# A change to a kernel

A Trainium2 kernel in raw Bass. Each change is traced through the code before it is run; then its result is given, and at the end why.

## The inputs

The reference program's inputs, by name, type and shape:

~~~text
x: float32 [8, 128, 256]
ctx_2048: float32 [8, 128, 256]
mask_BxS2_bk0: bool [8, 128]
g_xattn: float32 [4]
g_ffn: float32 [4]
L0_xattn_Wq: float32 [256, 256]
L0_xattn_Wk: float32 [256, 256]
L0_xattn_Wv: float32 [256, 256]
L0_ffn_w_gate: float32 [1024, 256]
L0_ffn_w_up: float32 [1024, 256]
L0_ffn_w_down: float32 [256, 1024]
L1_xattn_ln_w: float32 [256]
L1_xattn_ln_b: float32 [256]
L1_xattn_wq: float32 [2048, 256]
L1_xattn_wq_scale: float32 []
L1_xattn_q_in_scale: float32 [256]
L1_xattn_wqx: float32 [2048, 256]
L1_xattn_wqx_scale: float32 []
L1_xattn_qx_in_scale: float32 [256]
L1_xattn_wk: float32 [1024, 256]
L1_xattn_wk_scale: float32 []
L1_xattn_k_in_scale: float32 [256]
L1_xattn_wv: float32 [1024, 256]
L1_xattn_wv_scale: float32 []
L1_xattn_v_in_scale: float32 [256]
L1_xattn_w_kv_x: float32 [2048, 256]
L1_xattn_qln_w: float32 [128]
L1_xattn_qln_b: float32 [128]
L1_xattn_kln_w: float32 [128]
L1_xattn_kln_b: float32 [128]
L1_xattn_qxln_w: float32 [128]
L1_xattn_qxln_b: float32 [128]
L1_xattn_kxln_w: float32 [128]
L1_xattn_kxln_b: float32 [128]
L1_xattn_wproj: float32 [256, 4096]
L1_xattn_proj_w_scale: float32 []
L1_xattn_proj_in_scale: float32 []
L1_xattn_proj_smooth: float32 [4096]
L1_ffn_ln1_w: float32 [256]
L1_ffn_ln2_w: float32 [256]
L1_ffn_Wq: float32 [256, 256]
L1_ffn_Wk: float32 [256, 256]
L1_ffn_Wv: float32 [256, 256]
L1_ffn_Wo: float32 [256, 256]
L1_ffn_A: float32 [256, 16]
L1_ffn_B: float32 [16, 1024]
L1_ffn_W_in_base: float32 [1024, 256]
L1_ffn_W_up_base: float32 [1024, 256]
L1_ffn_W_down: float32 [256, 1024]
L2_xattn_Wq: float32 [256, 256]
L2_xattn_bq: float32 [256]
L2_xattn_Wkv: float32 [256, 512]
L2_xattn_bkv: float32 [512]
L2_xattn_Wp: float32 [256, 256]
L2_xattn_bp: float32 [256]
L2_ffn_gate_w: float32 [256, 8]
L2_ffn_w1: float32 [8, 256, 128]
L2_ffn_b1: float32 [8, 128]
L2_ffn_w2: float32 [8, 128, 256]
L2_ffn_b2: float32 [8, 256]
L2_ffn_shared_w1: float32 [256, 256]
L2_ffn_shared_b1: float32 [256]
L2_ffn_shared_w2: float32 [256, 256]
L2_ffn_shared_b2: float32 [256]
L3_ffn_SU_ug: float32 [256]
L3_ffn_SU_dp: float32 [1024]
L3_ffn_Wscale_ug: float32 [2048]
L3_ffn_Wscale_dp: float32 [256]
L3_ffn_W_up: float32 [1024, 256]
L3_ffn_W_gate: float32 [1024, 256]
L3_ffn_W_down: float32 [256, 1024]
~~~

## The kernel

This version passes the check below. Parts that the changes do not touch are left out, as marked.

~~~python
from contextlib import ExitStack
import concourse.bass as bass
from concourse import mybir
ALU = mybir.AluOpType
ACT = mybir.ActivationFunctionType
AX = mybir.AxisListType
F32 = mybir.dt.float32
BF16 = mybir.dt.bfloat16
U8 = mybir.dt.uint8
U16 = mybir.dt.uint16
P = 128
NB = 8
D = 256
KC = D // P
G = 2
STEPS = NB // G
FF = 1024
FC = FF // P
MAGIC = 1.5 * 2.0 ** 23
NEG = -1.0e30
class Flag:
    def __init__(self, sem, per=1):
        self.sem, self.per, self.base = sem, per, 0
    def at(self, i, g, k=0):
        return self.nth(i, G * k + g)
    def nth(self, i, n):
        return i * (G * self.per) + (self.base + n + 1)
class StepFlag(Flag):
    def at(self, i, k=0):
        return i * self.per + (self.base + k + 1)
class Chain:
    def __init__(self, eng, sem):
        self.eng, self.sem, self.n = eng, sem, 0
    def link(self, ins):
        ins.then_inc(self.sem, 1)
        self.n += 1
        self.eng.wait_ge(self.sem, self.n)
# ... lines 38 to 48 left out
def program(nc, t, out, layers=8):
    with ExitStack() as ctx:
        def sb(name, shape, dt=F32):
            return ctx.enter_context(nc.sbuf_tensor(name, shape, dt))
        def sem(name):
            return ctx.enter_context(nc.semaphore(name))
        def flag(name, per=1):
            return Flag(sem(name), per)
        def step_flag(name, per=1):
            return StepFlag(sem(name), per)
        X = sb("X", [P, NB, D])
# ... lines 60 to 64 left out
        small = sb("small", [P, G, 96])
        eps5 = sb("eps5", [P, 1])
        minus_half = sb("minus_half", [P, 96])
        ident = sb("ident", [P, P])
# ... lines 69 to 74 left out
        ctxT = sb("ctxT", [P, G, KC, P])
        PS = ctx.enter_context(nc.psum_tensor("PS", [P, NB, 512], F32))
        def bank(g, n):
            return PS[:, 4 * g + n, :]
# ... lines 79 to 83 left out
        def view(tile, at, *shape, dt=F32):
            n = 1
            for s in shape:
                n *= s
            words = n * (2 if dt in (BF16, U16) else 4) // 4
            v = tile[:, at:at + words]
            if dt != F32:
                v = v.bitcast(dt)
            names = ["a", "b", "c", "d", "e"][:len(shape)]
            if len(shape) > 1:
                v = v.rearrange(f"p ({' '.join(names)}) -> p {' '.join(names)}", **dict(zip(names, shape)))
            return v, at + words
# ... lines 96 to 104 left out
        ctx_read = [sem(f"ctx_read{g}") for g in range(G)]
        ctx_base = [0]
        def ctx_loaded(eng, i, g):
            eng.wait_ge(ctx_in[g], i * 16 + 16 * (ctx_base[0] + 1))
# ... lines 109 to 113 left out
        x_done = flag("x_done")
# ... lines 115 to 118 left out
        def norm_vector(dve, ch, i, again=None):
# ... lines 120 to 123 left out
            for g in range(G):
                b = i * G + g
                dve.wait_ge(rstd_ready.sem, rstd_ready.at(i, g))
                normed = nc.vector.tensor_scalar(xn[:, g, :], X[:, b, :], moments[:, g, 0:1], rstd[:, g, :],
# ... lines 128 to 131 left out
                else:
                    normed.then_inc(xn_ready.sem, 1)
        def norm_gpsimd(pool, ch, i):
            for g in range(G):
                pool.wait_ge(stats_ready.sem, stats_ready.at(i, g))
                ch.link(nc.gpsimd.tensor_tensor(rstd[:, g, :], moments[:, g, 1:2], eps5[:], ALU.add))
                nc.gpsimd.tensor_tensor(rstd[:, g, :], rstd[:, g, :], minus_half[:, 0:1],
                                        ALU.pow).then_inc(rstd_ready.sem, 1)
# ... lines 140 to 145 left out
        def norm_scalar(act, i):
            for g in range(G):
                act.wait_ge(xnT_done.sem, xnT_done.at(i, g))
                nc.scalar.copy(xT[:, :, g, :], bank(g, 0)[:, 0:D].rearrange("p (k t) -> p k t", k=KC)).then_inc(xT_ready.sem, 1)
        def rsqrt_vector(ch, x, n):
            y, z = root[:, 0, 0:n], root[:, 1, 0:n]
            i32 = mybir.dt.int32
            ch.link(nc.vector.tensor_single_scalar(y.bitcast(i32), x.bitcast(i32), 1, ALU.arith_shift_right))
            ch.link(nc.vector.tensor_scalar(y.bitcast(i32), y.bitcast(i32), -1.0, float(0x5F3759DF), ALU.mult, ALU.add))
            for step in range(3):
                ch.link(nc.vector.scalar_tensor_tensor(z, y, -0.5, y, ALU.mult, ALU.mult))
                ch.link(nc.vector.tensor_tensor(z, z, x, ALU.mult))
                ch.link(nc.vector.scalar_tensor_tensor(y, z, 1.5, y, ALU.add, ALU.mult))
            return y
# ... lines 160 to 170 left out
        HA, DA = 32, 8
        TA = HA // 4
        wA_q, n_ = view(early, 0, KC, D)
        wA_kv, n_ = view(early, n_, KC, 2 * D)
# ... lines 175 to 199 left out
        def ctx_sync(sp, i):
            for g in range(G):
                sp.wait_ge(ctx_read[g], i + (ctx_base[0] + 1))
                sp.dma_start(ctxT[:, g], t["ctxT"][:, :, i * G + g, :]).then_inc(ctx_in[g], 16)
        def A_tensor(pe, i):
            norm_tensor(pe, i)
            for g in range(G):
# ... lines 207 to 211 left out
                last.then_inc(ctx_read[g], 1)
# ... lines 213 to 224 left out
            def weigh(r):
                g, half = divmod(r, 2)
                for j in range(4):
                    pe.wait_ge(A_exp.sem, A_exp.nth(i, 4 * r + j))
                    for m in range(4):
                        h = 4 * half + m + TA * j
                        last = nc.tensor.matmul(bank(1, g)[:, (DA + 1) * h:(DA + 1) * (h + 1)], A_[r % 2]["p"][:, j, m, :],
                                                A_[g]["v1"][:, h, :], start=True, stop=True)
                last.then_inc(A_pv.sem, 1)
            for r in range(4):
                g, half = divmod(r, 2)
# ... lines 236 to 238 left out
                for j in range(4):
                    if r:
                        pe.wait_ge(A_exp.sem, A_exp.nth(i, 4 * r - 4 + j))
# ... lines 242 to 244 left out
                        last = nc.tensor.matmul(bank(0, j)[:, m * P:(m + 1) * P], A_[g]["kT"][rows, tt, :],
                                                A_[g]["qT"][rows, tt, :], start=True, stop=True)
# ... lines 247 to 250 left out
        def A_scalar(act, ch, i):
            norm_scalar(act, i)
            for g in range(G):
                act.wait_ge(A_qkv.sem, A_qkv.at(i, g))
                nc.scalar.activation(A_[g]["sq"][:, 0, :], bank(g, 1)[:, 0:D], ACT.Square)
                nc.scalar.activation(A_[g]["sq"][:, 1, :], bank(g, 2)[:, 0:D], ACT.Square).then_inc(A_sq.sem, 1)
            for n, name in enumerate(("qT", "kT")):
                for g in range(G):
                    act.wait_ge(A_turned.sem, A_turned.at(i, g, 2 * n))
                    nc.scalar.copy(A_[g][name][:, 0:4, :].rearrange("p a b -> p (a b)"), bank(g, 2 * n)).then_inc(A_turned_act.sem, 1)
            for r in range(4):
                if r >= 2:
                    act.wait_ge(A_pv.sem, A_pv.nth(i, r - 2))
                for j in range(4):
                    act.wait_ge(A_scores.sem, A_scores.nth(i, 4 * r + j))
                    nc.scalar.activation(A_[r % 2]["p"][:, j].rearrange("p a b -> p (a b)"), bank(0, j), ACT.Exp,
                                         scale=DA ** -0.5).then_inc(A_exp.sem, 1)
        def A_gpsimd(pool, ch, i):
            norm_gpsimd(pool, ch, i)
        def A_vector(dve, ch, i):
# ... lines 271 to 275 left out
                ch.link(nc.vector.tensor_reduce(small[:, g, 0:2 * HA], A_[g]["sq"].rearrange("p a (h d) -> p (a h) d", d=DA), AX.X, ALU.add))
# ... lines 277 to 288 left out
            for g in range(G):
                b = i * G + g
                dve.wait_ge(A_pv.sem, A_pv.nth(i, 2 * g + 1))
# ... lines 292 to 298 left out
        def add_to_x(dve, ch, b, res, scale):
            nc.vector.scalar_tensor_tensor(X[:, b, :], res, scale, X[:, b, :], ALU.mult, ALU.add).then_inc(x_done.sem, 1)
        SUB.append((ctx_sync, A_tensor, A_scalar, A_gpsimd, A_vector))
        WPROJ = 16384
        n_ = WPROJ
# ... lines 304 to 309 left out
        n_ = 1536
# ... lines 311 to 362 left out
        def B_tensor(pe, i):
# ... lines 364 to 375 left out
            for g in range(G):
                pe.wait_ge(B_qT.sem, B_qT.at(i, g))
                for w, at in ((0, 2), (1, 0)):
                    for n in range(2):
                        for k in range(KC):
                            last = nc.tensor.matmul(bank(g, at + n), B_[g]["qT"][:, k, :], qB[w][:, k, n * 512:(n + 1) * 512],
                                                    start=k == 0, stop=k == KC - 1)
                last.then_inc(B_gateup.sem, 1)
            for g in range(G):
                pe.wait_ge(B_h.sem, B_h.at(i, g))
                for a in range(FC):
                    last = nc.tensor.transpose(banks(g, 2)[:, a * P:(a + 1) * P], B_[g]["h2"][:, a * P:(a + 1) * P], ident[:])
# ... lines 388 to 404 left out
        def B_scalar(act, ch, i):
            norm_scalar(act, i)
            for g in range(G):
                act.wait_ge(B_qturned.sem, B_qturned.at(i, g))
                nc.scalar.copy(B_[g]["qT"].rearrange("p a b -> p (a b)"), bank(g, 0)[:, 0:P].bitcast(BF16)).then_inc(B_qT.sem, 1)
            for g in range(G):
                act.wait_ge(B_gateup.sem, B_gateup.at(i, g))
                nc.scalar.activation(B_[g]["silu"], banks(g, 2), ACT.Silu, scale=small[:, g, 4:5]).then_inc(B_silu.sem, 1)
            for g in range(G):
                act.wait_ge(B_hturned.sem, B_hturned.at(i, g))
                nc.scalar.copy(B_[g]["hT"].rearrange("p a b -> p (a b)"), banks(g, 2)).then_inc(B_hT.sem, 1)
            for g in range(G):
                act.wait_ge(B_hqturned.sem, B_hqturned.at(i, g))
                nc.scalar.copy(B_[g]["hqT"].rearrange("p a b -> p (a b)"), bank(g, 2).bitcast(BF16)).then_inc(B_hqT.sem, 1)
        def B_gpsimd(pool, ch, i):
            norm_gpsimd(pool, ch, i)
        def quantize(ch, g, src, scaled, whole, norm, done, at, scales):
            s = small[:, g, at:at + 1]
            r = small[:, g, at + 1:at + 2]
            ch.link(nc.vector.tensor_reduce(s, src, AX.X, ALU.max, apply_absolute_value=True))
            ch.link(nc.vector.tensor_scalar(s, s, norm, 1e-5, ALU.mult, ALU.max))
            ch.link(nc.vector.reciprocal(r, s))
            ch.link(nc.vector.tensor_scalar(r, r, 127.0 * norm, None, ALU.mult))
            ch.link(nc.vector.tensor_scalar(scaled, src, r, MAGIC, ALU.mult, ALU.add))
            scales()
            nc.vector.tensor_scalar(whole, scaled, MAGIC, 127.0, ALU.subtract, ALU.min).then_inc(done, 1)
        def B_vector(dve, ch, i):
# ... lines 432 to 439 left out
            for g in range(G):
# ... lines 441 to 443 left out
                for s in (4, 2, 1):
                    a = h.rearrange("p (o two s) -> p o two s", two=2, s=s * P)
                    b = h2.rearrange("p (o two s) -> p o two s", two=2, s=s * P)
                    add = nc.vector.tensor_tensor(b[:, :, 0, :], a[:, :, 0, :], a[:, :, 1, :], ALU.add)
# ... lines 448 to 457 left out
                    ch.link(nc.vector.tensor_scalar(small[:, g, 11:12], small[:, g, 10:11], gates[:, 1, 0:1], None, ALU.mult))
                quantize(ch, g, banks(g, 0), B_[g]["h"], B_[g]["hq"], 1.0 / 32, B_hq.sem, 8, scales)
            for g in range(G):
                dve.wait_ge(B_down.sem, B_down.at(i, g))
                add_to_x(dve, ch, i * G + g, bank(g, 3)[:, 0:D], small[:, g, 11:12])
        SUB.append((None, B_tensor, B_scalar, B_gpsimd, B_vector))
        HC, KVH, DC = 16, 8, 128
        ROUNDS = 8
        wC, n_ = {}, 0
        for name, a, w in (("q", KC, 2048), ("qx", KC, 2048), ("k", KC, 1024), ("v", KC, 1024), ("kvx", KC, 2048), ("proj", 32, D)):
            wC[name], n_ = view(late, n_, a, w)
            if name != "proj":
                LOADS[2].append((wC[name], "C_" + name))
        col = sb("C_col", [P, 52])
# ... lines 472 to 491 stand in the diff
        C_rstd2 = flag("C_rstd2")
# ... lines 493 to 501 stand in the diff
        C_p = flag("C_p", ROUNDS)
        C_pturned = flag("C_pturned", ROUNDS)
        C_pT = flag("C_pT", ROUNDS)
        C_o = flag("C_o", ROUNDS)
        C_cat = flag("C_cat", ROUNDS)
# ... lines 507 to 516 stand in the diff
            at = 0
            for name in ("q", "qx", "k", "kvx"):
                w = wC[name] if name != "kvx" else wC[name][:, :, 0:1024]
                heads = w.shape[2] // DC
                for k in range(KC):
                    v = w[:, k, :].rearrange("p (h d) -> p h d", d=DC)
                    c = centre[:, at:at + heads]
                    ch.link(nc.vector.tensor_reduce(c, v, AX.X, ALU.add))
                    ch.link(nc.vector.tensor_scalar(c, c, 1.0 / DC, None, ALU.mult))
                    ch.mark(nc.vector.tensor_tensor(v, v, c.unsqueeze(2).broadcast_to([P, heads, DC]), ALU.subtract))
                    at += heads
            nc.vector.memset(root[:, 0, :], 1.0).then_inc(C_prepared, 1)
        BEFORE[2, 4] = C_before_vector
        BEFORE[2, 1] = lambda pe, ch: pe.wait_ge(C_prepared, 1)
        def to_fp8(ch, y, m, t, out):
            ch.link(nc.vector.tensor_single_scalar(m.bitcast(U16), y.bitcast(U16), 0x7F80, ALU.bitwise_and))
            ch.link(nc.vector.tensor_scalar(m, m, 2.0 ** -6, 1.5 * 2.0 ** 20, ALU.max, ALU.mult))
            ch.link(nc.vector.tensor_tensor(t, y, m, ALU.add))
            return nc.vector.tensor_tensor(out, t, m, ALU.subtract)
        def C_vector(dve, ch, i):
# ... lines 537 to 543 left out
                                        ALU.subtract, ALU.mult).then_inc(xn_ready.sem, 1)
            for g in range(G):
                c = C_[g]
                dve.wait_ge(xT_ready.sem, xT_ready.at(i, g))
                for n in range(4):
                    for k in range(KC):
                        at = n * KC + k
                        last = nc.vector.tensor_scalar(c["t_in"][:, at * P:(at + 1) * P], xT[:, k, g, :], inv[:, at:at + 1], 448.0,
                                                       ALU.mult, ALU.min)
                ch.link(last)
                ch.link(nc.vector.tensor_scalar(c["y_in"], c["t_in"], -448.0, None, ALU.max))
                ch.link(to_fp8(ch, c["y_in"], c["m_in"], c["t_in"], c["t_in"]))
                for n in range(4):
                    for k in range(KC):
# ... lines 558 to 613 stand in the diff
                for k in range(KC):
# ... lines 615 to 716 stand in the diff
        wD = {}
        for name, a, w in (("q", KC, 512), ("k", KC, 512), ("v", KC, D), ("o", KC, D), ("a", KC, 16)):
            wD[name], n_ = view(early, n_, a, w)
            LOADS["3 attention"].append((wD[name], "D_" + name))
        wD["b"], n_ = view(early, n_, FF)
        LOADS["3 attention"].append((wD["b"][0:16, :], "D_b"))
        n_ = 0
        for name, a, w in (("in", KC, FF), ("up", KC, FF), ("down", FC, D)):
            wD[name], n_ = view(late, n_, a, w)
            LOADS[3].append((wD[name], "D_" + name))
        LATE_4 = n_
        D_col = sb("D_col", [P, 4])
        D_mask = sb("D_mask", [P, P])
        D_mask4 = sb("D_mask4", [P, 4, P], BF16)
# ... lines 731 to 733 left out
        D_ = [{} for _ in range(G)]
        for g in range(G):
            w, n_ = work[:, g, :], 0
            D_[g]["p"], n_ = view(w, n_, 16, P)
            D_[g]["pT"], n_ = view(w, n_, 16, P)
# ... lines 739 to 742 left out
        n_ = 5888
        D_oT = sb("D_oT", [P, KC, G, P])
        D_aoT, _ = view(work[:, 0, :], 0, KC, G * P)
        D_mod, _ = view(work[:, 0, :], 512, D)
        D_prod, _ = view(work[:, 0, :], 768, D)
        D_silu, _ = view(work[:, 1, :], 0, FC, D)
        D_m, _ = view(work[:, 1, :], 2048, FC, D)
# ... lines 750 to 782 left out
        def D_vector(dve, ch, i):
            def again(g):
                nc.vector.tensor_tensor_reduce(D_[g]["xb"], xn[:, g, :], xn[:, g, :], 1.0 / D, 0.0, ALU.mult, ALU.add,
# ... lines 786 to 790 left out
            for g in range(G):
                dve.wait_ge(D_scores.sem, D_scores.at(i, g))
                mx = small[:, g, 0:16]
                s = PS[:, 4 * g:4 * g + 4, :].rearrange("p j (t k) -> p (j t) k", t=4)
                ch.link(nc.vector.tensor_reduce(mx, s, AX.X, ALU.max))
                nc.vector.tensor_scalar(mx, mx, -DD ** -0.5, None, ALU.mult).then_inc(D_max.sem, 1)
            for g in range(G):
                dve.wait_ge(D_pturned.sem, D_pturned.at(i, g))
                s = PS[:, 4 * g:4 * g + 4, :].rearrange("p j x -> p (j x)")
                nc.vector.tensor_copy(D_[g]["pT"].rearrange("p a b -> p (a b)"), s).then_inc(D_pT.sem, 1)
            for g in range(G):
                dve.wait_ge(D_pv.sem, D_pv.at(i, g))
                ch.link(nc.vector.reciprocal(small[:, g, 32:48], small[:, g, 16:32]))
# ... lines 804 to 812 left out
            nc.vector.tensor_tensor(D_m.rearrange("p a b -> p (a b)"), D_silu.rearrange("p a b -> p (a b)"),
                                    PS[:, 4:8, :].rearrange("p j x -> p (j x)"), ALU.mult).then_inc(D_ms_ready.sem, 1)
# ... lines 815 to 818 left out
        def D_gpsimd(pool, ch, i):
            norm_gpsimd(pool, ch, i)
            for g in range(G):
                pool.wait_ge(D_ms.sem, D_ms.at(i, g))
                ch.link(nc.gpsimd.tensor_tensor(rstd[:, g, :], moments[:, g, 1:2], eps6[:], ALU.add))
                nc.gpsimd.tensor_tensor(rstd[:, g, :], rstd[:, g, :], minus_half[:, 0:1], ALU.pow).then_inc(D_rstd2.sem, 1)
        def D_scalar(act, ch, i):
            for g in range(G):
                act.wait_ge(xnT_done.sem, xnT_done.at(i, g))
                for m, dst in enumerate((xT, x2T)):
                    for k in range(KC):
                        last = nc.scalar.activation(dst[:, k, g, :], bank(g, 0)[:, k * P:(k + 1) * P], ACT.Copy,
                                                    scale=D_col[:, 2 * m + k:2 * m + k + 1])
                last.then_inc(xT_ready.sem, 1)
            for g in range(G):
                act.wait_ge(D_qkv.sem, D_qkv.at(i, g))
                nc.scalar.copy(D_[g]["v"], bank(g, 3)[:, 0:D])
                nc.scalar.copy(D_[g]["qk"].rearrange("p a b -> p (a b)"), banks(g, 1)).then_inc(D_qkvs.sem, 1)
            for g in range(G):
                act.wait_ge(D_max.sem, D_max.at(i, g))
                for n in range(16):
                    last = nc.scalar.activation(D_[g]["p"][:, n, :], bank(g, n // 4)[:, (n % 4) * P:(n % 4 + 1) * P], ACT.Exp,
                                                scale=DD ** -0.5, bias=small[:, g, n:n + 1], accum_out=small[:, g, 16 + n:17 + n])
                last.then_inc(D_exp.sem, 1)
            for g in range(G):
                act.wait_ge(D_oturned.sem, D_oturned.at(i, g))
                nc.scalar.copy(D_oT[:, :, g, :], bank(g, 1)[:, 0:D].rearrange("p (k t) -> p k t", k=KC)).then_inc(D_oTs.sem, 1)
            act.wait_ge(D_ao.sem, D_ao.at(i))
            nc.scalar.copy(D_aoT.rearrange("p a b -> p (a b)"), bank(0, 2)).then_inc(D_aos.sem, 1)
# ... lines 848 to 850 left out
            nc.scalar.activation(D_silu.rearrange("p a b -> p (a b)"), PS[:, 0:4, :].rearrange("p j x -> p (j x)"), ACT.Silu).then_inc(D_silus.sem, 1)
# ... lines 852 to 885 left out
                    last = nc.tensor.matmul(bank(g, 0)[:, h * DD:(h + 1) * DD], D_[g]["pT"][:, n, :], D_[g]["v"][:, h * DD:(h + 1) * DD],
                                            start=True, stop=True)
# ... lines 888 to 924 left out
        HE, DE, TE = 16, 16, 8
        ROWS = 64
        n_ = LATE_4
# ... lines 928 to 931 left out
        E_bias, n_ = view(late, n_, 4 * D)
        LOADS[4].append((E_bias, "E_bias"))
        LATE_5 = n_
        E_kT, _ = view(early, 0, TE, NB * P, dt=BF16)
        E_vs = sb("E_vs", [P, 2, D])
        E_v, _ = view(work[:, 0, :], 4096, NB, D)
        E_vq, _ = view(work[:, 1, :], 5120, NB, D, dt=BF16)
# ... lines 939 to 979 left out
        def E_before_tensor(pe, ch):
            pe.wait_ge(x_done.sem, 4 * NB)
            with pe.Fori(0, STEPS) as i:
# ... lines 983 to 987 left out
                for g in range(G):
                    pe.wait_ge(E_kstack.sem, E_kstack.at(i, g))
                    for tt in range(TE):
                        last = nc.tensor.transpose(bank(g, 1).bitcast(BF16)[:, tt * P:(tt + 1) * P],
                                                   E_[g]["stack"][:, 2 * tt:2 * tt + 2].rearrange("p a b c -> p (a b c)"), ident_b[:])
                        if tt == 0:
                            last.then_inc(ctx_read[g], 1)
# ... lines 995 to 1007 left out
        def E_before_vector(dve, ch):
# ... lines 1009 to 1032 left out
            nc.vector.tensor_reduce(vm, E_v.rearrange("p b d -> p d b"), AX.X, ALU.max, apply_absolute_value=True).then_inc(E_vmax, 1)
# ... lines 1034 to 1037 left out
            nc.vector.tensor_scalar(E_vq, E_v, MAGIC, MAGIC, ALU.add, ALU.subtract).then_inc(E_prepared, 1)
# ... lines 1039 to 1042 left out
        def E_tensor(pe, i):
# ... lines 1044 to 1055 left out
            def scores(u):
                h, g = divmod(u, G)
                if h == 0:
                    pe.wait_ge(E_qTs.sem, E_qTs.at(i, g))
                else:
                    pe.wait_ge(E_exp.sem, E_exp.nth(i, u - G))
                r = slice(ROWS * (h % 2), ROWS * (h % 2) + ROWS)
                for n in range(2):
                    last = nc.tensor.matmul(bank(g, 2 + n), E_[g]["qT"][r, h // 2, :], E_kT[r, h // 2, n * 512:(n + 1) * 512],
                                            start=True, stop=True)
                last.then_inc(E_scores.sem, 1)
            def turn(u):
                g = u % G
                pe.wait_ge(E_pb.sem, E_pb.nth(i, u))
                if u >= G:
                    pe.wait_ge(E_pT.sem, E_pT.nth(i, u - G))
# ... lines 1072 to 1074 left out
            def weigh(u):
                h, g = divmod(u, G)
                pe.wait_ge(E_pT.sem, E_pT.nth(i, u))
                for b in range(NB):
                    last = nc.tensor.matmul(bank(g, 0)[:, h * DE:(h + 1) * DE], E_[g]["pT"][:, b, :], E_vq[:, b, h * DE:(h + 1) * DE],
                                            start=b == 0, stop=b == NB - 1)
                last.then_inc(E_pv.sem, 1)
# ... lines 1082 to 1101 left out
        def E_scalar(act, ch, i):
            norm_scalar(act, i)
            for g in range(G):
                act.wait_ge(E_qturned.sem, E_qturned.at(i, g))
                nc.scalar.copy(E_[g]["qT"].rearrange("p a b -> p (a b)"), bank(g, 0).bitcast(BF16)).then_inc(E_qTs.sem, 1)
            def turn(u):
                g = u % G
                act.wait_ge(E_pturned.sem, E_pturned.nth(i, u))
                if u >= G:
                    act.wait_ge(E_pv.sem, E_pv.nth(i, u - G))
                nc.scalar.copy(E_[g]["pT"].rearrange("p a b -> p (a b)"), bank(g, 1).bitcast(BF16)).then_inc(E_pT.sem, 1)
            for u in range(HE * G):
                h, g = divmod(u, G)
                act.wait_ge(E_max.sem, E_max.nth(i, u))
                if u >= G:
                    act.wait_ge(E_pb.sem, E_pb.nth(i, u - G))
                nc.scalar.activation(E_[g]["e"], banks(g, 2), ACT.Exp, scale=small[:, g, h:h + 1],
                                     bias=small[:, g, 48 + h:49 + h], accum_out=small[:, g, 64 + h:65 + h]).then_inc(E_exp.sem, 1)
# ... lines 1120 to 1122 left out
            for g in range(G):
                act.wait_ge(E_oturned.sem, E_oturned.at(i, g))
                nc.scalar.copy(E_[g]["oT"].rearrange("p a b -> p (a b)"), bank(g, 1)[:, 0:D]).then_inc(E_oTs.sem, 1)
        def E_vector(dve, ch, i):
# ... lines 1127 to 1139 left out
            def maximum(h, g):
                dve.wait_ge(E_scores.sem, E_scores.at(i, g, h))
                ch.link(nc.vector.tensor_reduce(small[:, g, 80:81], banks(g, 2), AX.X, ALU.max))
                nc.vector.tensor_scalar(small[:, g, 48 + h:49 + h], small[:, g, 80:81], small[:, g, 32 + h:33 + h],
                                        5.541263545158426, ALU.mult, ALU.add).then_inc(E_max.sem, 1)
            for u in range(G):
                maximum(0, u)
            for u in range(HE * G):
                h, g = divmod(u, G)
                dve.wait_ge(E_exp.sem, E_exp.nth(i, u))
                if u >= G:
                    dve.wait_ge(E_pturned.sem, E_pturned.nth(i, u - G))
                nc.vector.tensor_scalar(E_[g]["pb"], E_[g]["e"], MAGIC, MAGIC, ALU.add, ALU.subtract).then_inc(E_pb.sem, 1)
# ... lines 1153 to 1166 left out
        n_ = LATE_5
# ... lines 1168 to 1177 left out
        F_h, _ = view(work[:, 0, :], 0, 10, D)
# ... lines 1179 to 1242 left out
        def F_scalar(act, ch, i):
# ... lines 1244 to 1247 left out
            for n in range(5):
                act.wait_ge(F_hidden.sem, F_hidden.at(i, n))
                for m in range(2):
                    last = nc.scalar.activation(F_h[:, 2 * n + m, :], HIDDEN[n % 4][:, m * D:(m + 1) * D], ACT.Gelu,
                                                bias=F_col[:, 2 * n + m:2 * n + m + 1])
# ... lines 1253 to 1297 left out
        G_on, n_ = view(work[:, 0, :], 4096, NB, P)
        G_off, n_ = view(work[:, 0, :], n_, NB, P)
        LOADS[6].append((G_mask8[:], "G_mask"))
        G_valid = sb("G_valid", [P, NB])
        G_ = [{} for _ in range(G)]
# ... lines 1303 to 1316 left out
        def G_before_vector(dve, ch):
            flat = lambda v: v.rearrange("p a b -> p (a b)")
# ... lines 1319 to 1328 left out
        def G_vector(dve, ch, i):
            norm_vector(dve, ch, i)
            for g in range(G):
                b = i * G + g
                dve.wait_ge(G_scores.sem, G_scores.at(i, g))
                s, mx = G_[g]["s"], small[:, g, 0:1]
# ... lines 1335 to 1354 left out
                nc.scalar.copy(G_[g]["pT"], bank(g, 1)[:, 0:P]).then_inc(G_pT.sem, 1)
# ... lines 1356 to 1369 left out
                nc.tensor.matmul(bank(g, 2)[:, 0:D], G_[g]["pT"], G_[g]["v"], start=True, stop=True).then_inc(G_o.sem, 1)
        SUB.append((G_sync, G_tensor, G_scalar, B_gpsimd, G_vector))
        n_ = LATE_7
# ... lines 1373 to 1376 left out
        H_row, n_ = view(late, n_, D)
# ... lines 1378 to 1383 left out
        H_rT, _ = view(work[:, 0, :], 0, KC, D)
        H_silu, _ = view(work[:, 0, :], 512, FC, D)
        H_h, _ = view(work[:, 0, :], 2560, FC, D)
        H_h2, _ = view(work[:, 1, :], 0, FC, D)
        H_yT, _ = view(work[:, 1, :], 2048, FC, D)
# ... lines 1389 to 1478 left out
        def _(sp):
# ... lines 1480 to 1533 left out
        def _(pool):
# ... lines 1535 to 1546 left out
        def _(act):
# ... lines 1548 to 1551 left out
        def _(pe):
# ... lines 1553 to 1558 left out
        def _(dve):
# ... lines 1560 to 1642 left out
~~~

## The check

Each version is built for the chip and then run in the instruction-level simulator with its race detector on. The run must end, and the outputs must be finite and agree with the reference within bounds. A version can fail by a data race, a semaphore race, a deadlock, NaN or inf, wrong values, a read of memory that it has not written, or a refusal by the build. The simulator fills memory that was never written with NaN and refuses most reads of bytes that still belong to an earlier tile. The race detector takes semaphore waits and drains, with what follows from them, as order. Queue order serves between TensorE's matmuls and transposes, except in the row-tile case below; on another engine it does not order a compute instruction's write after an earlier compute instruction's read, whatever the distance. It also counts as data races, when nothing orders them, two engines on one PSUM bank and 32-partition quadrant, reads included; two matmuls from different row tiles of one tiling mode into one bank and quadrant; and two Pool instructions in which different Q7 cores both read or both write the same 16 partitions, the cores being counted from each operand's start partition. A wait on an engine's compute instruction covers its earlier compute instructions. Most reads of SBUF or PSUM bytes last written under another tensor's name are refused, padding included.

## Change 1, to the kernel above

~~~diff
--- before.py
+++ after.py
@@ -472,20 +472,21 @@
         c_ln_w, c_ln_b, c_in, c_head, c_smooth = col[:, 0:2], col[:, 2:4], col[:, 4:12], col[:, 12:20], col[:, 20:52]
         inv = sb("C_inv", [P, 40])
         scalar = sb("C_scalar", [P, 6])
-        square = sb("C_square", [P, 3])
+        square = sb("C_square", [P, 2, 8])
         out_scale = sb("C_out_scale", [P, 1])
         LOADS[2] += [(col[:], "C_col"), (scalar[:], "C_scalar")]
         centre = sb("C_centre", [P, 96])
         C_ = [{} for _ in range(G)]
         for g in range(G):
             w, n_ = work[:, g, :], 0
-            for name in ("kn", "qn", "kT", "qT", "v", "cat", "p", "pT"):
+            for name in ("kn", "qn", "kT", "qT", "cat", "p", "pT"):
                 C_[g][name], n_ = view(w, n_, 4, P)
             C_[g]["t"], n_ = view(w, n_, 4, P)
             C_[g]["y"], n_ = view(w, n_, 4, P, dt=BF16)
             C_[g]["m"], n_ = view(w, n_, 4, P, dt=BF16)
-            C_[g]["xs"], n_ = view(w, n_, 4, KC, P)
-            C_[g]["t_in"], _ = view(w, 6 * 512, 8 * P)
+            C_[g]["v"], n_ = view(w, n_, 2, 4, P)
+            C_[g]["xs"] = sb(f"C_xs{g}", [P, 4, KC, P])
+            C_[g]["t_in"], _ = view(w, 5 * 512, 8 * P)
             C_[g]["y_in"], _ = view(w, 0, 8 * P, dt=BF16)
             C_[g]["m_in"], _ = view(w, 512, 8 * P, dt=BF16)
         C_stats2 = flag("C_stats2")
@@ -493,9 +494,13 @@
         C_xs = flag("C_xs")
         C_kvq = flag("C_kvq", ROUNDS)
         C_sq = flag("C_sq", ROUNDS)
+        C_v = flag("C_v", ROUNDS // 2)
+        C_sd = flag("C_sd", ROUNDS)
         C_kqn = flag("C_kqn", ROUNDS)
-        C_kqturned = flag("C_kqturned", ROUNDS)
-        C_kqT = flag("C_kqT", ROUNDS)
+        C_kturned = flag("C_kturned", ROUNDS // 2)
+        C_kT = flag("C_kT", ROUNDS // 2)
+        C_qturned = flag("C_qturned", ROUNDS)
+        C_qT = flag("C_qT", ROUNDS)
         C_scores = flag("C_scores", ROUNDS)
         C_max = flag("C_max", ROUNDS)
         C_exp = flag("C_exp", ROUNDS)
@@ -507,10 +512,24 @@
         C_out = flag("C_out")
         WEIGHT_USERS.update({(2, 4), (2, 2)})
         C_prepared = sem("C_prepared")
+        KBANK, VBANK, QBANK, TBANK, SBANK, PBANK, OBANK, OUTBANK = range(NB)
+        heads4 = lambda n: PS[:, n, :].rearrange("p (h d) -> p h d", h=4)
+        over_head = lambda v: v.unsqueeze(2).broadcast_to([P, 4, P])
+        flat = lambda v: v.rearrange("p a b -> p (a b)")
+        def in_turn(stages):
+            units = [(g, r) for r in range(ROUNDS) for g in range(G)]
+            for n in range(len(units) + max(lag for lag, _ in stages)):
+                for lag, stage in stages:
+                    if 0 <= n - lag < len(units):
+                        stage(*units[n - lag])
         def C_before_vector(dve, ch):
             ch.mark(nc.vector.reciprocal(inv[:, 0:8], c_in))
             ch.mark(nc.vector.reciprocal(inv[:, 8:40], c_smooth))
-            ch.link(nc.vector.tensor_tensor(square[:], scalar[:, 0:3], scalar[:, 0:3], ALU.mult))
+            ch.link(nc.vector.memset(square[:].rearrange("p a b -> p (a b)"), 1.0))
+            for cross, at, n in ((0, 0, 0), (1, 0, 1), (0, 4, 2)):
+                sq, w_ln, scale = square[:, cross, at:at + 4], c_head[:, 4 * cross + at // 2:4 * cross + at // 2 + 1], scalar[:, n:n + 1]
+                ch.link(nc.vector.tensor_scalar(sq, sq, scale, scale, ALU.mult, ALU.mult))
+                ch.link(nc.vector.tensor_tensor(w_ln, w_ln, scale, ALU.mult))
             ch.link(nc.vector.tensor_scalar(square[:], square[:], 1.0 / DC, None, ALU.mult))
             ch.link(nc.vector.tensor_tensor(out_scale[:], scalar[:, 4:5], scalar[:, 5:6], ALU.mult))
             ch.link(nc.vector.tensor_tensor(out_scale[:], out_scale[:], gates[:, 0, 1:2], ALU.mult))
@@ -558,56 +577,46 @@
                         at = n * KC + k
                         last = nc.vector.tensor_scalar(c["xs"][:, n, k, :], c["t_in"][:, at * P:(at + 1) * P], c_in[:, at:at + 1], None, ALU.mult)
                 last.then_inc(C_xs.sem, 1)
-            for r in range(ROUNDS):
-                cross, half = r // 4, r % 2
-                for g in range(G):
-                    c = C_[g]
-                    dve.wait_ge(C_sq.sem, C_sq.at(i, g, r))
-                    ss = small[:, g, 0:8]
-                    if half == 0:
-                        nc.vector.tensor_reduce(ss[:, 4:8], c["kn"], AX.X, ALU.add)
-                    ch.link(nc.vector.tensor_reduce(ss[:, 0:4], c["qn"], AX.X, ALU.add))
-                    n = 8 if half == 0 else 4
-                    ch.link(nc.vector.tensor_scalar(ss[:, 0:4], ss[:, 0:4], square[:, cross:cross + 1], 1e-5, ALU.mult, ALU.add))
-                    if half == 0:
-                        ch.link(nc.vector.tensor_scalar(ss[:, 4:8], ss[:, 4:8], square[:, 2:3] if not cross else 1.0 / DC, 1e-5,
-                                                        ALU.mult, ALU.add))
-                    rs = rsqrt_vector(ch, ss[:, 0:n], n)
-                    ch.link(nc.vector.tensor_scalar(rs[:, 0:4], rs[:, 0:4], scalar[:, cross:cross + 1], None, ALU.mult))
-                    if half == 0 and not cross:
-                        ch.link(nc.vector.tensor_scalar(rs[:, 4:8], rs[:, 4:8], scalar[:, 2:3], None, ALU.mult))
-                    if half == 0:
-                        nc.vector.tensor_tensor(c["kn"], bank(g, 0).rearrange("p (h d) -> p h d", h=4),
-                                                rs[:, 4:8].unsqueeze(2).broadcast_to([P, 4, P]), ALU.mult)
-                    nc.vector.tensor_tensor(c["qn"], bank(g, 2).rearrange("p (h d) -> p h d", h=4),
-                                            rs[:, 0:4].unsqueeze(2).broadcast_to([P, 4, P]), ALU.mult).then_inc(C_kqn.sem, 1)
-                for g in range(G):
-                    dve.wait_ge(C_scores.sem, C_scores.at(i, g, r))
-                    mx = small[:, g, 8:12]
-                    ch.link(nc.vector.tensor_reduce(mx, bank(g, 2).rearrange("p (h d) -> p h d", h=4), AX.X, ALU.max))
-                    nc.vector.tensor_scalar(mx, mx, -DC ** -0.5, None, ALU.mult).then_inc(C_max.sem, 1)
-                for g in range(G):
-                    c = C_[g]
-                    dve.wait_ge(C_exp.sem, C_exp.at(i, g, r))
-                    ch.link(nc.vector.reciprocal(small[:, g, 16:20], small[:, g, 12:16]))
-                    nc.vector.tensor_tensor(c["p"], c["p"], small[:, g, 16:20].unsqueeze(2).broadcast_to([P, 4, P]),
-                                            ALU.mult).then_inc(C_p.sem, 1)
-                for g in range(G):
-                    c = C_[g]
-                    dve.wait_ge(C_o.sem, C_o.at(i, g, r))
-                    smooth = inv[:, 8 + 4 * r:12 + 4 * r].unsqueeze(2).broadcast_to([P, 4, P])
-                    ch.link(nc.vector.tensor_tensor(c["t"], bank(g, 1).rearrange("p (h d) -> p h d", h=4), smooth, ALU.mult))
-                    ch.link(nc.vector.tensor_scalar(c["y"], c["t"], 448.0, -448.0, ALU.min, ALU.max))
-                    to_fp8(ch, c["y"], c["m"], c["t"], c["cat"]).then_inc(C_cat.sem, 1)
-            for g in range(G):
-                dve.wait_ge(C_out.sem, C_out.at(i, g))
-                add_to_x(dve, ch, i * G + g, bank(g, 3)[:, 0:D], out_scale[:])
+            def normed(g, r):
+                c, rs = C_[g], small[:, g, 0:8]
+                dve.wait_ge(C_sd.sem, C_sd.at(i, g, r))
+                if r % 2 == 0:
+                    nc.vector.tensor_tensor(c["kn"], heads4(KBANK), over_head(rs[:, 4:8]), ALU.mult)
+                nc.vector.tensor_tensor(c["qn"], heads4(QBANK), over_head(rs[:, 0:4]), ALU.mult).then_inc(C_kqn.sem, 1)
+            def largest(g, r):
+                mx = small[:, g, 8:12]
+                dve.wait_ge(C_scores.sem, C_scores.at(i, g, r))
+                ch.link(nc.vector.tensor_reduce(mx, heads4(SBANK), AX.X, ALU.max))
+                nc.vector.tensor_scalar(mx, mx, -DC ** -0.5, None, ALU.mult).then_inc(C_max.sem, 1)
+            def probabilities(g, r):
+                c = C_[g]
+                dve.wait_ge(C_exp.sem, C_exp.at(i, g, r))
+                ch.link(nc.vector.reciprocal(small[:, g, 16:20], small[:, g, 12:16]))
+                nc.vector.tensor_tensor(c["p"], c["p"], over_head(small[:, g, 16:20]), ALU.mult).then_inc(C_p.sem, 1)
+            def rounded(g, r):
+                c = C_[g]
+                dve.wait_ge(C_o.sem, C_o.at(i, g, r))
+                ch.link(nc.vector.tensor_tensor(c["t"], heads4(OBANK), over_head(inv[:, 8 + 4 * r:12 + 4 * r]), ALU.mult))
+                ch.link(nc.vector.tensor_scalar(c["y"], c["t"], 448.0, -448.0, ALU.min, ALU.max))
+                to_fp8(ch, c["y"], c["m"], c["t"], c["cat"]).then_inc(C_cat.sem, 1)
+            in_turn([(2, largest), (2, probabilities), (0, normed), (3, rounded)])
+            for g in range(G):
+                dve.wait_ge(C_out.sem, C_out.at(i, G - 1))
+                add_to_x(dve, ch, i * G + g, PS[:, OUTBANK, g * D:(g + 1) * D], out_scale[:])
         def C_gpsimd(pool, ch, i):
             norm_gpsimd(pool, ch, i)
             for g in range(G):
                 pool.wait_ge(C_stats2.sem, C_stats2.at(i, g))
                 ch.link(nc.gpsimd.tensor_tensor(rstd[:, g, :], moments[:, g, 1:2], eps5[:], ALU.add))
                 nc.gpsimd.tensor_tensor(rstd[:, g, :], rstd[:, g, :], minus_half[:, 0:1], ALU.pow).then_inc(C_rstd2.sem, 1)
+            def deviations(g, r):
+                n = 8 if r % 2 == 0 else 4
+                rs = small[:, g, 0:n]
+                pool.wait_ge(C_sq.sem, C_sq.at(i, g, r))
+                ch.link(nc.gpsimd.tensor_tensor(rs, rs, square[:, r // 4, 0:n], ALU.mult))
+                ch.link(nc.gpsimd.tensor_tensor(rs, rs, eps5[:, 0:1].broadcast_to([P, n]), ALU.add))
+                nc.gpsimd.tensor_tensor(rs, rs, minus_half[:, 0:n], ALU.pow).then_inc(C_sd.sem, 1)
+            in_turn([(0, deviations)])
         def C_scalar(act, ch, i):
             for g in range(G):
                 act.wait_ge(xnT_done.sem, xnT_done.at(i, g))
@@ -615,102 +624,118 @@
                     last = nc.scalar.activation(xT[:, k, g, :], bank(g, 0)[:, k * P:(k + 1) * P], ACT.Identity,
                                                 scale=c_ln_w[:, k:k + 1], bias=c_ln_b[:, k:k + 1])
                 last.then_inc(xT_ready.sem, 1)
-            for r in range(ROUNDS):
-                cross, half = r // 4, r % 2
-                flat = lambda v: v.rearrange("p a b -> p (a b)")
-                for g in range(G):
-                    c = C_[g]
-                    act.wait_ge(C_kvq.sem, C_kvq.at(i, g, r))
-                    if half == 0:
-                        nc.scalar.activation(flat(c["kn"]), bank(g, 0), ACT.Square)
-                        nc.scalar.activation(flat(c["v"]), bank(g, 1), ACT.Copy, scale=scalar[:, 3:4] if not cross else 1.0)
-                    nc.scalar.activation(flat(c["qn"]), bank(g, 2), ACT.Square).then_inc(C_sq.sem, 1)
-                for g in range(G):
-                    c = C_[g]
-                    act.wait_ge(C_kqturned.sem, C_kqturned.at(i, g, r))
-                    h = 4 * cross
-                    if half == 0:
-                        nc.scalar.activation(flat(c["kT"]), bank(g, 0), ACT.Identity, scale=c_head[:, h + 2:h + 3], bias=c_head[:, h + 3:h + 4])
-                    nc.scalar.activation(flat(c["qT"]), bank(g, 1), ACT.Identity, scale=c_head[:, h:h + 1],
-                                         bias=c_head[:, h + 1:h + 2]).then_inc(C_kqT.sem, 1)
-                for g in range(G):
-                    c = C_[g]
-                    act.wait_ge(C_max.sem, C_max.at(i, g, r))
+            def squares(g, r):
+                c, cross, half = C_[g], r // 4, r % 2
+                act.wait_ge(C_kvq.sem, C_kvq.at(i, g, r))
+                if half == 0:
                     for h in range(4):
-                        last = nc.scalar.activation(c["p"][:, h, :], bank(g, 2)[:, h * P:(h + 1) * P], ACT.Exp, scale=DC ** -0.5,
-                                                    bias=small[:, g, 8 + h:9 + h], accum_out=small[:, g, 12 + h:13 + h])
-                    last.then_inc(C_exp.sem, 1)
-                for g in range(G):
-                    c = C_[g]
-                    act.wait_ge(C_pturned.sem, C_pturned.at(i, g, r))
-                    nc.scalar.copy(flat(c["pT"]), bank(g, 0)).then_inc(C_pT.sem, 1)
+                        nc.scalar.activation(c["kn"][:, h, :], PS[:, KBANK, h * P:(h + 1) * P], ACT.Square,
+                                             accum_out=small[:, g, 4 + h:5 + h])
+                for h in range(4):
+                    last = nc.scalar.activation(c["qn"][:, h, :], PS[:, QBANK, h * P:(h + 1) * P], ACT.Square,
+                                                accum_out=small[:, g, h:h + 1])
+                last.then_inc(C_sq.sem, 1)
+                if half == 0:
+                    nc.scalar.activation(flat(c["v"][:, (r // 2) % 2]), PS[:, VBANK, :], ACT.Copy,
+                                         scale=scalar[:, 3:4] if not cross else 1.0).then_inc(C_v.sem, 1)
+            def k_and_q(g, r):
+                c, h = C_[g], 4 * (r // 4)
+                if r % 2 == 0:
+                    act.wait_ge(C_kturned.sem, C_kturned.at(i, g, r // 2))
+                    nc.scalar.activation(flat(c["kT"]), PS[:, TBANK, :], ACT.Identity, scale=c_head[:, h + 2:h + 3],
+                                         bias=c_head[:, h + 3:h + 4]).then_inc(C_kT.sem, 1)
+                act.wait_ge(C_qturned.sem, C_qturned.at(i, g, r))
+                nc.scalar.activation(flat(c["qT"]), PS[:, TBANK, :], ACT.Identity, scale=c_head[:, h:h + 1],
+                                     bias=c_head[:, h + 1:h + 2]).then_inc(C_qT.sem, 1)
+            def exps(g, r):
+                c = C_[g]
+                act.wait_ge(C_max.sem, C_max.at(i, g, r))
+                for h in range(4):
+                    last = nc.scalar.activation(c["p"][:, h, :], PS[:, SBANK, h * P:(h + 1) * P], ACT.Exp, scale=DC ** -0.5,
+                                                bias=small[:, g, 8 + h:9 + h], accum_out=small[:, g, 12 + h:13 + h])
+                last.then_inc(C_exp.sem, 1)
+            def p_T(g, r):
+                act.wait_ge(C_pturned.sem, C_pturned.at(i, g, r))
+                nc.scalar.copy(flat(C_[g]["pT"]), PS[:, PBANK, :]).then_inc(C_pT.sem, 1)
+            in_turn([(2, exps), (0, squares), (1, k_and_q), (2, p_T)])
         def C_tensor(pe, i):
             norm_tensor(pe, i)
             def project(dst, src, w, c0):
                 for k in range(KC):
                     last = nc.tensor.matmul(dst, src(k), w[:, k, c0:c0 + 512], start=k == 0, stop=k == KC - 1)
                 return last
-            for r in range(ROUNDS):
+            def projections(g, r):
+                c = C_[g]
                 cross, quad, half = r // 4, (r // 2) % 2, r % 2
-                for g in range(G):
-                    c = C_[g]
-                    if r == 0:
-                        pe.wait_ge(C_xs.sem, C_xs.at(i, g))
-                    if r == 4:
-                        ctx_loaded(pe, i, g)
-                    x_of = lambda n: (lambda k: c["xs"][:, n, k, :])
-                    ctx_of = lambda k: ctxT[:, g, k, :]
-                    if half == 0:
-                        if r:
-                            pe.wait_ge(C_cat.sem, C_cat.at(i, g, r - 1))
-                        if not cross:
-                            project(bank(g, 0), x_of(2), wC["k"], 512 * quad)
-                            project(bank(g, 1), x_of(3), wC["v"], 512 * quad)
-                        else:
-                            project(bank(g, 0), ctx_of, wC["kvx"], 512 * quad)
-                            last = project(bank(g, 1), ctx_of, wC["kvx"], 1024 + 512 * quad)
-                            if quad:
-                                last.then_inc(ctx_read[g], 1)
-                    project(bank(g, 2), x_of(cross), wC["qx" if cross else "q"], 1024 * quad + 512 * half).then_inc(C_kvq.sem, 1)
-                for g in range(G):
-                    c = C_[g]
-                    pe.wait_ge(C_kqn.sem, C_kqn.at(i, g, r))
-                    if half == 0:
-                        for h in range(4):
-                            nc.tensor.transpose(bank(g, 0)[:, h * P:(h + 1) * P], c["kn"][:, h, :], ident[:])
-                    if half:
-                        pe.wait_ge(C_cat.sem, C_cat.at(i, g, r - 1))
+                x_of = lambda n: (lambda k: c["xs"][:, n, k, :])
+                ctx_of = lambda k: ctxT[:, g, k, :]
+                if r == 0:
+                    pe.wait_ge(C_xs.sem, C_xs.at(i, g))
+                if r == 4:
+                    ctx_loaded(pe, i, g)
+                if 2 * r + g:
+                    pe.wait_ge(C_kqn.sem, C_kqn.nth(i, 2 * r + g - 1))
+                    pe.wait_ge(C_v.sem, C_v.nth(i, G * ((r + 1) // 2) - 1 if half or g == 0 else 2 * (r // 2)))
+                if half == 0:
+                    if not cross:
+                        project(PS[:, KBANK, :], x_of(2), wC["k"], 512 * quad)
+                        project(PS[:, VBANK, :], x_of(3), wC["v"], 512 * quad)
+                    else:
+                        project(PS[:, KBANK, :], ctx_of, wC["kvx"], 512 * quad)
+                        last = project(PS[:, VBANK, :], ctx_of, wC["kvx"], 1024 + 512 * quad)
+                        if quad:
+                            last.then_inc(ctx_read[g], 1)
+                project(PS[:, QBANK, :], x_of(cross), wC["qx" if cross else "q"], 1024 * quad + 512 * half).then_inc(C_kvq.sem, 1)
+            def turn_k(g, r):
+                pe.wait_ge(C_kqn.sem, C_kqn.at(i, g, r))
+                if r % 2 == 0:
+                    if 2 * r + g:
+                        pe.wait_ge(C_qT.sem, C_qT.nth(i, 2 * r + g - 1))
                     for h in range(4):
-                        last = nc.tensor.transpose(bank(g, 1)[:, h * P:(h + 1) * P], c["qn"][:, h, :], ident[:])
-                    last.then_inc(C_kqturned.sem, 1)
-                for g in range(G):
-                    c = C_[g]
-                    pe.wait_ge(C_kqT.sem, C_kqT.at(i, g, r))
-                    for h in range(4):
-                        last = nc.tensor.matmul(bank(g, 2)[:, h * P:(h + 1) * P], c["qT"][:, h, :], c["kT"][:, 2 * half + h // 2, :],
-                                                start=True, stop=True)
-                    last.then_inc(C_scores.sem, 1)
-                for g in range(G):
-                    c = C_[g]
-                    pe.wait_ge(C_p.sem, C_p.at(i, g, r))
-                    for h in range(4):
-                        last = nc.tensor.transpose(bank(g, 0)[:, h * P:(h + 1) * P], c["p"][:, h, :], ident[:])
-                    last.then_inc(C_pturned.sem, 1)
-                for g in range(G):
-                    c = C_[g]
-                    pe.wait_ge(C_pT.sem, C_pT.at(i, g, r))
-                    for h in range(2):
-                        last = nc.tensor.matmul(bank(g, 1)[:, h * D:(h + 1) * D], c["v"][:, 2 * half + h, :],
-                                                c["pT"][:, 2 * h:2 * h + 2, :].rearrange("p a b -> p (a b)"), start=True, stop=True)
-                    last.then_inc(C_o.sem, 1)
-                for g in range(G):
-                    c = C_[g]
-                    pe.wait_ge(C_cat.sem, C_cat.at(i, g, r))
-                    for h in range(4):
-                        last = nc.tensor.matmul(bank(g, 3)[:, 0:D], c["cat"][:, h, :], wC["proj"][:, 4 * r + h, :],
-                                                start=r == 0 and h == 0, stop=r == ROUNDS - 1 and h == 3)
-                    if r == ROUNDS - 1:
-                        last.then_inc(C_out.sem, 1)
+                        last = nc.tensor.transpose(PS[:, TBANK, h * P:(h + 1) * P], C_[g]["kn"][:, h, :], ident[:])
+                    last.then_inc(C_kturned.sem, 1)
+            def turn_q(g, r):
+                if r % 2 == 0:
+                    pe.wait_ge(C_kT.sem, C_kT.at(i, g, r // 2))
+                else:
+                    pe.wait_ge(C_qT.sem, C_qT.nth(i, 2 * r + g - 1))
+                for h in range(4):
+                    last = nc.tensor.transpose(PS[:, TBANK, h * P:(h + 1) * P], C_[g]["qn"][:, h, :], ident[:])
+                last.then_inc(C_qturned.sem, 1)
+            def scores(g, r):
+                c = C_[g]
+                pe.wait_ge(C_qT.sem, C_qT.at(i, g, r))
+                if 2 * r + g:
+                    pe.wait_ge(C_exp.sem, C_exp.nth(i, 2 * r + g - 1))
+                for h in range(4):
+                    last = nc.tensor.matmul(PS[:, SBANK, h * P:(h + 1) * P], c["qT"][:, h, :], c["kT"][:, 2 * (r % 2) + h // 2, :],
+                                            start=True, stop=True)
+                last.then_inc(C_scores.sem, 1)
+            def turn_p(g, r):
+                pe.wait_ge(C_p.sem, C_p.at(i, g, r))
+                if 2 * r + g:
+                    pe.wait_ge(C_pT.sem, C_pT.nth(i, 2 * r + g - 1))
+                for h in range(4):
+                    last = nc.tensor.transpose(PS[:, PBANK, h * P:(h + 1) * P], C_[g]["p"][:, h, :], ident[:])
+                last.then_inc(C_pturned.sem, 1)
+            def weigh(g, r):
+                c = C_[g]
+                pe.wait_ge(C_pT.sem, C_pT.at(i, g, r))
+                pe.wait_ge(C_v.sem, C_v.at(i, g, r // 2))
+                if 2 * r + g:
+                    pe.wait_ge(C_cat.sem, C_cat.nth(i, 2 * r + g - 1))
+                for h in range(2):
+                    last = nc.tensor.matmul(PS[:, OBANK, h * D:(h + 1) * D], c["v"][:, (r // 2) % 2, 2 * (r % 2) + h, :],
+                                            c["pT"][:, 2 * h:2 * h + 2, :].rearrange("p a b -> p (a b)"), start=True, stop=True)
+                last.then_inc(C_o.sem, 1)
+            def out(g, r):
+                pe.wait_ge(C_cat.sem, C_cat.at(i, g, r))
+                for h in range(4):
+                    last = nc.tensor.matmul(PS[:, OUTBANK, g * D:(g + 1) * D], C_[g]["cat"][:, h, :], wC["proj"][:, 4 * r + h, :],
+                                            start=r == 0 and h == 0 and g == 0, stop=r == ROUNDS - 1 and h == 3 and g == G - 1)
+                if r == ROUNDS - 1:
+                    last.then_inc(C_out.sem, 1)
+            in_turn([(2, scores), (0, projections), (1, turn_k), (3, weigh), (1, turn_q), (2, turn_p), (4, out)])
         SUB.append((ctx_sync, C_tensor, C_scalar, C_gpsimd, C_vector))
         HD_, DD = 16, 16
         n_ = 0
~~~

### Trace

1. The hunks, in order.
 - Tensors: `square` grows to [P, 2, 8]. In `work`, `v` becomes [2, 4, P] after `m`, `t_in` moves to word 2560, and `xs` becomes the tensors `C_xs0` and `C_xs1`.
 - Flags: `C_v`, `C_sd`, `C_kturned`, `C_kT`, `C_qturned`, `C_qT` replace `C_kqturned`, `C_kqT`.
 - Prologue: bank names K0 V1 Q2 T3 S4 P5 O6 OUT7, helper `in_turn`, new fill of `square`, `c_head` columns 0, 4, 2 multiplied by scalars.
 - DVE: stages `largest`, `probabilities`, `normed`, `rounded`; final add reads bank 7.
 - Pool: new `deviations`.
 - ACT: squares with `accum_out` into `small`, `k_and_q`, `exps`, `p_T`.
 - PE: seven stages with lags 0 to 4.

2. Layout. Seven views of 512 words reach 3584, `t` 4096, `y` 4352, `m` 4608, `v` 5632. `E_vq` at 5120 with 1024 words already reaches 6144, so `v` is in bounds. `t_in` 2560:3584 covers `p` and `pT`; `y_in` covers `kn`, `m_in` covers `qn`. All three are dead at `last.then_inc(C_xs.sem, 1)`; ACT writes `kn` only after C_kvq, whose projection follows C_xs. `xs` is written by DVE under its own name before PE reads it. The growth is 8192 B for `xs` and 52 B for `square`; declarations of `early`, `late` and `work` are left out, so no total can be formed.

3. Is the arithmetic the same? `square` starts at 1.0; row 0 columns 0:4 become s0², row 1 columns 0:4 s1², row 0 columns 4:8 s2², row 1 columns 4:8 stay 1; then all are divided by 128. Pool computes (sum·square + 1e-5)^-0.5, the old quantity without the later factor s. That factor moves to `c_head[:, 4 * cross + at // 2]`: columns 0, 4, 2, read in `k_and_q` as `h` and `h + 2`. Biases are untouched and column 6 stays unscaled, as in the old cross case. Each product is linked. ACT and Pool see them after C_prepared, which PE waits for before any C_kvq. Equal.

4. Pool operands: `rs` and `square` are SBUF, `eps5[:, 0:1].broadcast_to([P, n])` and `minus_half[:, 0:n]` with n at most 8 of 96 are SBUF. No PSUM operand, and all start at partition 0, so each core keeps its partitions. Who fills `minus_half` beyond column 0? That line is left out. The read-after-write pairs are `ch.link`ed.

5. Semaphore counts. Let u = 2r+g. `C_kqn.at(i,g,r)` is 16i+u+1, and `nth(i, 2*r+g-1)` is the previous unit. C_v rises at even r only. At u=1: nth(0) = 1, v(0,0) read. At u=2 (r=1, g=0): 2*1-1 = 1, value 2. At u=4 (r=2, g=0): value 2. At u=5: nth(2), value 3. At u=14 (r=7, g=0): 2*4-1 = 7, value 8, the step's total. Each matches every V read due so far, and step i adds 8i with `per` 4. C_kT and C_kturned use `r // 2` with per 4, consistently.

6. Can the new order deadlock? At tick n PE issues scores(n-2), projections(n), turn_k(n-1), weigh(n-3), turn_q(n-1), turn_p(n-2), out(n-4).
 - projections(n) needs kqn(n-1): DVE tick n-1 first wants scores(n-3) and exps(n-3), from the first stages of PE and ACT at tick n-1; then Pool and squares(n-1), fed by projections(n-1). Already issued.
 - turn_q(n-1), even r, needs kT(n-1): ACT tick n passes exps(n-2), which needs largest(n-2) and scores(n-2), then squares(n), needing projections(n). Both precede turn_q on PE.
 - turn_p(n-2) needs probabilities(n-2), behind exps(n-2) only.
 - weigh(n-3) needs p_T(n-3) of ACT tick n-1 and cat(n-4) of DVE tick n-1, behind normed(n-1). Available.
 Ends: ticks 16 to 19 run only older units, with the same dependencies. DVE's rounded(15) at tick 18 meets weigh(15) at tick 18. No cycle.

7. PSUM banks. K and Q: PE rewrites after kqn(u-1), and DVE reads them after C_sd, itself after ACT's C_sq. V: the ACT copy comes after the C_sq increment, so kqn does not cover it; the separate C_v wait does. T: `turn_k` waits qT(u-1); `turn_q` waits kT(u) or, at odd r, qT(u-1). S: waits exp(u-1), and DVE's read ended before C_max. P: waits pT(u-1). O: waits cat(u-1). Norm transposes use banks 0 and 4. K is first written after C_xs(0), following xT_ready(0); S after qT(0), an ACT increment later than both xT copies. At step i+1 the transposes wait for DVE's normalisation, later in its queue than `add_to_x`, itself after C_out.

8. Bank 7 holds both groups. Does g=1's missing `start` add stale data? At u=0 `start=r == 0 and h == 0 and g == 0` clears the bits of the whole 2 KiB bank. By the Trainium skill's PSUM page, the matmul without first_mm then overwrites where the bit is clear; g=1 uses columns 256:512, disjoint. u=0 is issued first at tick 4, u=1 at tick 5, in PE order. No later start hits bank 7 in the step. Both adds wait `C_out.at(i, G - 1)`, so neither collides with PE's last write. This closes as correct.

9. SBUF reuse, middle unit u.
 - `qn`: ACT squares(u) waits C_kvq(u), PE tick u, after turn_q(u-2) of tick u-1.
 - `kT`: rewritten after kturned(u), PE tick u+1, while scores(u-2) was tick u.
 - `qT`: rewritten after qturned(u); scores(u-2) came earlier on PE.
 - `v`: the slot alternates by `(r // 2) % 2`; the last reader, weigh(u-6), ran at tick u-3.
 - `p`: exps(u) follows scores(u), tick u+2; turn_p(u-2) was tick u. `pT`: weigh(u-2), tick u+1, precedes turn_p(u).
 - `cat`: rounded(u) waits C_o(u), tick u+3; out(u-2) was tick u+2.
 - `small` 0:8: squares(u) follows kqn(u-1), covering DVE's read for u-2. Columns 8:12 are rewritten after scores(u), which waited exp(u-1). Columns 12:16 are rewritten after C_max(u), later than the reciprocal of u-2.
 - `small` 16:20: DVE reads at u-2, writes at u; queue order is no help, but the link in `largest` between them waits on a later DVE instruction.
 - `t`, `y`, `m`: unit u-1's links lie between two uses for one g; at the tail, rounded(14) lies between 13 and 15.

10. Context: `ctx_loaded` at r=4 for each g; `last.then_inc(ctx_read[g], 1)` fires at r=6 only, once per g and step, after the last `ctx_of` reads. `def out` shadows the parameter only within `C_tensor`.

11. Weighing. No fault was met on the printed lines. The riskiest new access is g=1's unstarted group in bank 7, closed by the bank-wide clear at u=0; next is the V bank, closed by the C_v wait. Residual risk is SBUF room for 8244 B and the unseen fill of `minus_half`. The forecast is a pass.

Verdict before the run: it passes the check (chance of passing: 82 in 100).

### Result

The version passed the check.

## Why change 1 passed

A near version failed with a data race:

~~~text
PsumBankConflict: PSUM bank conflict (core 0): PE WRITE(PS) and the earlier DVE READ(PS) both use PSUM bank 7, partitions 0-31, and nothing orders them: the earlier instruction is DVE instruction #703 and engine PE is only synchronized with DVE instructions through #702.
[cut]
~~~

From that version to this one:

~~~diff
--- before.py
+++ after.py
@@ -602,5 +602,5 @@
             in_turn([(2, largest), (2, probabilities), (0, normed), (3, rounded)])
             for g in range(G):
-                dve.wait_ge(C_out.sem, C_out.at(i, g))
+                dve.wait_ge(C_out.sem, C_out.at(i, G - 1))
                 add_to_x(dve, ch, i * G + g, PS[:, OUTBANK, g * D:(g + 1) * D], out_scale[:])
         def C_gpsimd(pool, ch, i):
@@ -733,5 +733,5 @@
                 for h in range(4):
                     last = nc.tensor.matmul(PS[:, OUTBANK, g * D:(g + 1) * D], C_[g]["cat"][:, h, :], wC["proj"][:, 4 * r + h, :],
-                                            start=r == 0 and h == 0 and g == 0, stop=r == ROUNDS - 1 and h == 3)
+                                            start=r == 0 and h == 0 and g == 0, stop=r == ROUNDS - 1 and h == 3 and g == G - 1)
                 if r == ROUNDS - 1:
                     last.then_inc(C_out.sem, 1)
~~~

Change 1 puts both groups' output sums into `OUTBANK`, bank 7, at `PS[:, OUTBANK, g * D:(g + 1) * D]`. The columns are disjoint but the bank is shared. The easiest break is therefore the final add: group 0's result is complete after `out(0, 7)`, while `out(1, 7)` still has four matmuls to write into bank 7.

The line that keeps it right is `dve.wait_ge(C_out.sem, C_out.at(i, G - 1))`. Both adds wait for group 1's increment, which follows PE's last write to the bank.

The near version waited `C_out.at(i, g)`, so group 0's add could read bank 7 during `out(1, 7)`. That PE stage waits only for `C_cat`, which covers DVE through the last rounding. The message fits: PE is synchronized through DVE #702, and the read is #703. The pair is likely the end of `rounded(1, 7)` and group 0's `add_to_x`.

The kernel before change 1 also waited per group, but its sums lay in `bank(g, 3)`, banks 3 and 7, so that wait was enough.

The deciding rule is in the stated check and the message, and the Trainium skill's PSUM page agrees: two engines on one bank and quadrant collide even on disjoint columns, and the chip raises `PSUM_COLLISION`.

The shared sum also needs the single start at `r == 0 and h == 0 and g == 0`. A start per group is not run.

The trace in hindsight. The forecast was right. Step 8 decided it: both adds wait `C_out.at(i, G - 1)`, so neither meets PE's last write to bank 7, and the one start in that bank leaves group 1's columns to be overwritten first.

The `C_v` values 1, 2, 2, 3 and 8, the lags in step 6 and the 8244 B of growth all hold.

Step 2 left the SBUF total open and step 4 left open who fills `minus_half` beyond column 0; both rested on left-out lines, and the pass settles both for the build and simulator. Step 7's claim about the next step's norm transposes also rests on the unprinted `norm_tensor`.

To carry over. When per-group PSUM results are merged into one bank and the writer does not wait for a group's reader before its next write there, make every reader on another engine wait for the last group's write to that bank and quadrant, not only for its own group's columns.
